# A change to a kernel

A Trainium2 kernel in raw Bass. Each change is traced through the code before it is run; then its result is given, and at the end why.

## The inputs

From the reference program:

~~~python
kernel_name = 'mk_lm_tower_d1_tok_ids768_r4_78b94b'
~~~

The reference program's inputs, by name, type and shape:

~~~text
x: int32 [16, 128]
mask_BS_i1_0: int32 [16, 128]
L0_tok_word_emb: float32 [50257, 192]
L0_tok_pos_emb: float32 [512, 192]
L0_tok_type_emb: float32 [2, 192]
L0_tok_ln_gamma: float32 [192]
L0_tok_ln_beta: float32 [192]
L0_attn_w_qkv: float32 [576, 192]
L0_attn_w_proj: float32 [192, 192]
L0_attn_b_proj: float32 [192]
L0_ffn_Wsc: float32 [192, 4]
L0_ffn_bsc: float32 [4]
L0_ffn_W1c: float32 [4, 192, 768]
L0_ffn_b1c: float32 [4, 768]
L0_ffn_W2c: float32 [4, 768, 192]
L0_ffn_b2c: float32 [4, 192]
L0_ffn_Wsu: float32 [192, 4]
L0_ffn_bsu: float32 [4]
L0_ffn_W1u: float32 [4, 192, 768]
L0_ffn_b1u: float32 [4, 768]
L0_ffn_W2u: float32 [4, 768, 192]
L0_ffn_b2u: float32 [4, 192]
~~~

## The kernel

This version passes the check below. Parts that the changes do not touch are left out, as marked.

~~~python
from contextlib import ExitStack
import concourse.bass as bass
from concourse import mybir
F32 = mybir.dt.float32
F16 = mybir.dt.float16
BF16 = mybir.dt.bfloat16
I32 = mybir.dt.int32
ALU = mybir.AluOpType
ACT = mybir.ActivationFunctionType
AX = mybir.AxisListType.X
ds = bass.ds
P = 128
SEQS = 16
NT = SEQS
N = NT * P
D = 192
# ... lines 17 to 25 left out
E = 4
CAP = N // E
TC = NT + E - 1
TU = (N - CAP) // P + E - 1
TT = TC + TU
EPS = 1e-5
XS = 2.0 ** 11
QS = 2.0 ** 4
VS = 2.0 ** -3
GS = 2.0 ** 6
UN = 1.0 / (XS * XS)
SCORE = HD ** -0.5 / (QS * QS)
TIE = 2.0 ** -28
LOWER = 1.0 - 2.0 ** -24
WE = 2 * F + FC * D
def upto(engine, semaphore, count):
    if not isinstance(count, int) or count > 0:
        engine.wait_ge(semaphore, count)
# ... lines 44 to 48 left out
def clip(count, most):
    return min(count, most) if isinstance(count, int) else count
def within(i, n):
    return not isinstance(i, int) or 0 <= i < n
def build(nc, ids, types, word, pos, type_emb, gamma, beta, wqkvp, b_proj,
          wr, br, wexp, b1, b2, xrows, prow_dram, out):
    with ExitStack() as ctx:
        def sb(name, shape, dt):
            return ctx.enter_context(nc.sbuf_tensor(name, shape, dt))
        def sem(name):
            return ctx.enter_context(nc.semaphore(name))
        ident = sb("ident", [P, P], F32)
        before = sb("before", [P, P], F16)
        ones = sb("ones", [P, P], F16)
        low_rows = sb("low_rows", [P, 1], F32)
# ... lines 64 to 70 stand in the diff
        ids_sb = sb("ids_sb", [P, NT + 1], I32)
        types_sb = sb("types_sb", [P, NT + 1], I32)
        types_f = sb("types_f", [P, NT + 1], F32)
        pos_sb = sb("pos_sb", [P, D], F32)
        ty = sb("ty", [P, 2, D], F32)
        gamma_sb = sb("gamma_sb", [P, D], F32)
        beta_sb = sb("beta_sb", [P, D], F32)
        bproj_sb = sb("bproj_sb", [P, D], F32)
        wr_sb = sb("wr_sb", [P, 2, 2 * E], F32)
        br_sb = sb("br_sb", [P, 2 * E], F32)
        b1_sb = sb("b1_sb", [P, 2 * E, FC], F32)
        b2_sb = sb("b2_sb", [P, 2 * E, D], F32)
        AC = 2 * QC + D + D
        w_hi = sb("w_hi", [P, AC], F16)
        w_lo = sb("w_lo", [P, AC], F16)
        w_mix = sb("w_mix", [P, AC], F16)
        w_tmp = sb("w_tmp", [P, AC], F16)
        stage = sb("stage", [P, 2, WE], F32)
        e_hi = sb("e_hi", [P, 2 * E, WE], F16)
        e_lo = sb("e_lo", [P, 2 * E, WE], F16)
# ... lines 91 to 102 left out
        t_hi = sb("t_hi", [P, 2 * DX], F16)
        t_lo = sb("t_lo", [P, 2 * DX], F16)
        q_low = sb("q_low", [P, QC], F16)
        q_sb = sb("q_sb", [P, 2, QC], F16)
        k_hi = sb("k_hi", [P, 2, QC], F16)
        k_lo = sb("k_lo", [P, 2, QC], F16)
# ... lines 109 to 127 left out
        pmax = sb("pmax", [P, R2], F32)
        eq = sb("eq", [P, R2, E], F32)
        seen = sb("seen", [P, 2, R2], F32)
        oh = sb("oh", [P, R2, E], F16)
        pm_rec = sb("pm_rec", [P, R2], F32)
        scale = sb("scale", [P, R2], F32)
        pm_c = sb("pm_c", [P, NT], F32)
        pmt = sb("pmt", [NT, P], F32)
        prow = sb("prow", [P, N], F32)
        crow = sb("crow", [P, N], F32)
        pml = sb("pml", [NT, P], F32)
        less = sb("less", [P, 2, N], F16)
# ... lines 140 to 142 left out
        ohx = sb("ohx", [P, NT + 1, E], F16)
        tot = sb("tot", [P, E], F32)
        tiles_i = sb("tiles_i", [P, E], I32)
        ends = sb("ends", [P, 3, 2 * E], F32)
        ge = sb("ge", [P, TC, E - 1], F32)
        tile_e = sb("tile_e", [P, TC], F32)
        pos2 = sb("pos2", [P, NT, E], F32)
        pos3 = sb("pos3", [P, NT, E], F32)
        slot = sb("slot", [P, NT], F32)
        slot_i = sb("slot_i", [P, NT], I32)
        slot_hi = sb("slot_hi", [P, NT], I32)
        slot_lo = sb("slot_lo", [P, NT], I32)
        slot_hf = sb("slot_hf", [P, NT], F32)
        slot_lf = sb("slot_lf", [P, NT], F32)
        valid = sb("valid", [P, NT], F32)
        tokv = sb("tokv", [P, NT], F32)
        scv = sb("scv", [P, NT], F32)
        st = stage[:, :, :].rearrange("p a n -> p (a n)")
        oh_s = st[:, 0:N // 2].bitcast(F16).rearrange("p (t s) -> p t s", t=NT)
        at0 = N // 2 + 3 * F
        oh_t = st[:, at0:at0 + NT * TC].rearrange("p (i t) -> p i t", i=NT)
        oh_m = st[:, at0 + NT * TC:at0 + 2 * NT * TC].bitcast(F16).rearrange("p (i a t) -> p i a t", i=NT, a=2)
        inv = sb("inv", [P, 2, TC], F32)
        empty = sb("empty", [P, TC], F32)
        out_f = sb("out_f", [P, TC], F32)
        experts = sb("experts", [1, TT], I32)
        idx_in = sb("idx_in", [P, TT], I32)
        idx_out = sb("idx_out", [P, TT], I32)
        slot_scale = sb("slot_scale", [P, TT], F32)
        now_in = sb("now_in", [P, 2, 1], I32)
        now_out = sb("now_out", [P, 2, 1], I32)
        act = st[:, N // 2:N // 2 + 2 * F].rearrange("p (a f) -> p a f", a=2)
        act_hi = st[:, N // 2 + 2 * F:N // 2 + 3 * F].bitcast(F16).rearrange("p (a f) -> p a f", a=2)
        act_lo = hs[:, 0:F].bitcast(F16).rearrange("p (a f) -> p a f", a=2)
        xg = hs[:, F:F + 2 * DX].rearrange("p (a d) -> p a d", a=2)
        xg_hi = hs[:, F + 2 * DX:F + 3 * DX].bitcast(F16).rearrange("p (a d) -> p a d", a=2)
        xg_lo = hs[:, F + 3 * DX:F + 4 * DX].bitcast(F16).rearrange("p (a d) -> p a d", a=2)
        yb = hs[:, F + 4 * DX:F + 4 * DX + D]
# ... lines 181 to 187 stand in the diff
        s_pm_st, s_pm_ld = [sem("s_pm_st0"), sem("s_pm_st1")], sem("s_pm_ld")
        s_gather, s_scatter = sem("s_gather"), sem("s_scatter")
        s_const, s_pconst, s_types, s_pt = sem("s_const"), sem("s_pconst"), sem("s_types"), sem("s_pt")
        s_dconst = sem("s_dconst")
        s_whi, s_wsplit, s_ehi, s_esplit = sem("s_whi"), sem("s_wsplit"), sem("s_ehi"), sem("s_esplit")
        s_warm = sem("s_warm")
        s_past_dve, s_past_pool, s_past_sp = sem("s_past_dve"), sem("s_past_pool"), sem("s_past_sp")
        s_tsel, s_e0 = sem("s_tsel"), sem("s_e0")
        s_st = [sem(f"s_st{n}") for n in range(3)]
        s_mv = [sem(f"s_mv{n}") for n in range(3)]
        s_ve = [sem(f"s_ve{n}") for n in range(3)]
# ... lines 199 to 202 left out
        s_Q, s_K, s_VY = sem("s_Q"), sem("s_K"), sem("s_VY")
        s_qlow, s_q, s_khi, s_klo = sem("s_qlow"), sem("s_q"), sem("s_khi"), sem("s_klo")
        s_v, s_h2 = sem("s_v"), sem("s_h2")
        s_S = [sem(f"s_S{r}") for r in range(RG)]
        s_max, s_nmax = sem("s_max"), sem("s_nmax")
        s_P = [sem(f"s_P{r}") for r in range(RG)]
        s_PT = [sem(f"s_PT{r}") for r in range(RG)]
        s_PTe = [sem(f"s_PTe{r}") for r in range(RG)]
        s_O, s_rd, s_att = sem("s_O"), sem("s_rd"), sem("s_att")
        s_xn2 = sem("s_xn2")
        s_X2, s_x2t, s_lg = sem("s_X2"), sem("s_x2t"), sem("s_lg")
# ... lines 214 to 220 stand in the diff
        s_XT, s_xhi, s_xlo = sem("s_XT"), sem("s_xhi"), sem("s_xlo")
        s_H = [sem("s_H0"), sem("s_H1")]
        s_g = [sem("s_g0"), sem("s_g1")]
        s_ghi, s_glo = sem("s_ghi"), sem("s_glo")
        s_Y, s_yb, s_y = sem("s_Y"), sem("s_yb"), sem("s_y")
        N_CONST = 8
        wide = lambda t: t.rearrange("p t d -> p (t d)")
        all_hi, all_lo = wide(e_hi[:, :, :]), wide(e_lo[:, :, :])
        def steps(engine, body):
            for i in range(-2, 5):
                body(i, i % 2)
            with engine.Fori(5, NT - 4, 2) as i:
                body(i, 1)
                body(i + 1, 0)
            for i in range(NT - 3, NT + 4):
                body(i, i % 2)
        def has_piece(i):
            return within(i, 4 * E)
        def piece_at(i, par, tensor):
# ... lines 240 to 246 stand in the diff
                    experts[0:1, ds(first, n)], engines=[looked_up], min_val=0, max_val=2 * E - 1,
                    skip_runtime_bounds_check_because="a count of E - 1 comparisons, plus 0 or E")[1]
            def one(t, **kw):
                e = (None, None)
                if looked_up and 0 <= t <= TT:
                    if t in (0, TC):
                        engine.wait_ge(s_route, 1 + (t == TC))
                    first = max(t - 1, 0)
                    found = lookup(first, min(t, TT - 1) - first + 1)
                    e = (found[0] if t > 0 else None, found[-1] if t < TT else None)
                body(t, t % 2, e, **kw)
            def two(t, **kw):
                e = lookup(t - 1, 3) if looked_up else (None, None, None)
                body(t, 0, e[0:2], **kw)
                body(t + 1, 1, e[1:3], **kw)
            for t in range(-2, 4):
                one(t, ranks=True)
            with engine.Fori(4, NT - 1, 2) as t:
                two(t, ranks=True)
            if NT - 1 in after:
                after[NT - 1]()
            for t in range(NT, TC + 1):
                one(t)
                if t in after:
                    after[t]()
            with engine.Fori(TC + 1, TT - 3, 2) as t:
                two(t)
            for t in range(TT - 2, TT + 2):
                one(t)
        block = ctx.enter_context(nc.Block())
        @block.sync
        def _(sp):
            sp.dma_start(ids_sb[:, 0:NT], ids).then_inc(s_ids, 16)
            sp.dma_start(types_sb[:, 0:NT], types).then_inc(s_emb, 16)
            sp.dma_start(wide(ty[:, :, :]), type_emb.broadcast_to([P, 2 * D])).then_inc(s_emb, 16)
            sp.dma_start(pos_sb[:, :], pos).then_inc(s_emb, 16)
            sp.dma_start(st[:, 0:AC], wqkvp[0]).then_inc(s_wqkv, 16)
            sp.dma_start(st[:, AC:2 * AC], wqkvp[1]).then_inc(s_wqkv, 16)
            sp.dma_start(gamma_sb[:, :], gamma.broadcast_to([P, D])).then_inc(s_small, 16)
            sp.dma_start(beta_sb[:, :], beta.broadcast_to([P, D])).then_inc(s_small, 16)
            sp.dma_start(bproj_sb[:, :], b_proj.broadcast_to([P, D])).then_inc(s_small, 16)
            sp.wait_ge(s_word, 16)
            sp.dma_start(wr_sb[:, :, :], wr).then_inc(s_biases, 16)
            sp.dma_start(br_sb[:, :], br.broadcast_to([P, 2 * E])).then_inc(s_biases, 16)
            sp.dma_start(b1_sb[:, :, :], b1).then_inc(s_biases, 16)
# ... lines 292 to 299 stand in the diff
                    alone(sp, s_past_sp)
                    load_piece(i + 1, 1 - par)
                if within(i - 2, NT):
                    b = i - 2
                    sp.wait_ge(s_h2, b + 1)
                    alone(sp, s_past_sp)
                    upto(sp, s_out0, 16 * b)
                    alone(sp, s_past_sp)
                    sp.dma_start(out[ds(b * P, P), :], h2[:, par, :]).then_inc(s_out0, 16)
                    sp.wait_ge(s_xn2, 2 * b + 2)
                    alone(sp, s_past_sp)
                    upto(sp, s_x, 16 * b)
# ... lines 312 to 317 stand in the diff
            for row, (source, ready, to) in enumerate(((pmt, s_pmt, prow), (pml, s_pml, crow))):
                sp.wait_ge(s_pm_st[row], 16)
                sp.dma_start(to[:, :], prow_dram[row:row + 1].broadcast_to([P, N])).then_inc(s_pm_ld, 16)
            sp.wait_ge(s_pm_ld, 32)
        @block.gpsimd
        def _(pool):
            pool.wait_ge(s_ids, 16)
            pool.memset(ids_sb[:, NT:], 0).then_inc(s_pconst, 1)
            pool.memset(types_sb[:, NT:], 0).then_inc(s_pconst, 1)
            pool.memset(minus_half[:, :], -0.5).then_inc(s_const, 1)
# ... lines 328 to 334 left out
            pool.affine_select(out=before[:, :], in_=ones[:, :], compare_op=ALU.is_gt, fill=0.0,
# ... lines 336 to 340 left out
            pool.wait_ge(s_emb, 16 * 3)
            pool.tensor_tensor(pos_sb[:, :], pos_sb[:, :], ty[:, 0, :], ALU.add).then_inc(s_pt, 1)
# ... lines 343 to 347 left out
            def embed(j, par):
                pool.tensor_tensor(we[:, par, :], ty[:, 1, :], types_f[:, ds(j, 1)].broadcast_to([P, D]),
                                   ALU.mult).then_inc(s_tsel, 1)
                pool.tensor_copy(now_in[:, par, :], ids_sb[:, ds(j, 1)]).then_inc(s_now_in, 1)
                pool.wait_ge(s_tsel, j + 1)
                pool.tensor_tensor(we[:, par, :], we[:, par, :], pos_sb[:, :], ALU.add).then_inc(s_e0, 1)
# ... lines 354 to 357 left out
                pool.indirect_dma_start(
                    out=we[:, par, :], out_offset=None, in_=word,
                    in_offset=bass.IndirectOffsetOnAxis(ap=now_in[:, par, :], axis=0),
                    compute_op=ALU.add).then_inc(s_word, 16)
            def rstd_of(n, count):
                pool.wait_ge(s_mv[n], count)
                alone(pool, s_past_pool)
                pool.tensor_scalar(vare[:, n, :], mv[:, n, 1:2], EPS, None, ALU.add).then_inc(s_ve[n], 1)
                if n > 0:
                    pool.tensor_scalar(mneg[:, n, :], mv[:, n, 0:1], -1.0, None, ALU.mult).then_inc(s_mneg[n], 1)
                pool.wait_ge(s_ve[n], count)
                pool.tensor_tensor(rstd[:, n, :], vare[:, n, :], minus_half[:, :], ALU.pow).then_inc(s_rs[n], 1)
            def centred(to, source, n, count, done):
                pool.wait_ge(s_rs[n], count)
                alone(pool, s_past_pool)
                pool.wait_ge(s_mneg[n], count)
                alone(pool, s_past_pool)
                for lo, at in ((0, 0), (P, D)):
                    pool.tensor_scalar(to[:, at:at + D - lo], source[:, lo:], mneg[:, n, :], rstd[:, n, :],
                                       ALU.add, ALU.mult).then_inc(done, 1)
            embed(0, 0)
            pool.wait_ge(s_word, 16)
            embed(1, 1)
            pool.wait_ge(s_small, 16 * 3)
            def body(i, par):
                j = i + 2
                if within(j, NT):
                    rstd_of(0, j + 1)
                    if within(j + 2, NT + 1):
                        pool.wait_ge(s_hg, j + 1)
                        alone(pool, s_past_pool)
                        pool.wait_ge(s_word, 16 * (j + 2))
# ... lines 390 to 395 left out
                    pool.tensor_tensor(wide(hb[:, ds(j % 4, 1), :]), h[:, par, :], bproj_sb[:, :],
                                       ALU.add).then_inc(s_hb, 1)
# ... lines 398 to 405 left out
            pool.iota(iota_s[:, :], pattern=[[1, P]], base=0, channel_multiplier=0,
                      allow_small_or_imprecise_dtypes=True).then_inc(s_const, 1)
            pool.iota(iota_t[:, :], pattern=[[1, TC]], base=0, channel_multiplier=0,
                      allow_small_or_imprecise_dtypes=True).then_inc(s_const, 1)
            pool.iota(token1[:, :], pattern=[[P, NT]], base=1, channel_multiplier=1,
                      allow_small_or_imprecise_dtypes=True).then_inc(s_const, 1)
            pool.affine_select(out=tie[:, :], in_=tie[:, :], compare_op=ALU.is_ge, fill=TIE,
                               base=0, pattern=[[-1, P]], channel_multiplier=1).then_inc(s_dconst, 1)
            pool.wait_ge(s_x, 16 * NT)
            pool.wait_ge(s_word, 16 * (NT + 1))
            pool.wait_ge(s_out0, 16 * NT)
            def tiles(t, par, e, ranks=False):
                g = t + 2
                if within(g, TT):
                    if isinstance(g, int) and g in (0, TC):
                        pool.wait_ge(s_route, 1 + (g == TC))
                    upto(pool, s_gather, 16 * g)
                    pool.tensor_copy(now_in[:, par, :], idx_in[:, ds(g, 1)]).then_inc(s_now_in, 1)
                    pool.wait_ge(s_now_in, NT + 1 + g + 1)
                    upto(pool, s_XT, g - 1)
                    alone(pool, s_past_pool)
                    pool.indirect_dma_start(
                        out=xg[:, par, :], out_offset=None, in_=xrows,
# ... lines 429 to 434 stand in the diff
                    pool.wait_ge(s_y, o + 1)
                    alone(pool, s_past_pool)
                    pool.indirect_dma_start(
                        out=out, out_offset=bass.IndirectOffsetOnAxis(ap=now_out[:, opar, :], axis=0),
                        in_=y[:, opar, :], in_offset=None, bounds_check=N - 1, oob_is_err=False,
                        compute_op=ALU.add).then_inc(s_scatter, 16)
            slot_steps(pool, tiles, {})
            pool.wait_ge(s_scatter, 16 * TT)
        @block.scalar
        def _(act_e):
            act_e.wait_ge(s_wqkv, 32)
            act_e.wait_ge(s_const, 5)
            act_e.activation(w_hi[:, :], st[:, 0:AC], ACT.Copy, scale=XS).then_inc(s_whi, 1)
            act_e.activation(w_tmp[:, :], st[:, AC:2 * AC], ACT.Copy, scale=low_rows[:, :]).then_inc(s_whi, 1)
# ... lines 449 to 451 left out
            def body(i, par):
                def exps(r):
                    if within(i, NT):
                        act_e.wait_ge(s_nmax, 2 * i + r // 2 + 1)
                        upto(act_e, s_PT[r], i)
                        for c in range(CH):
                            ins = act_e.activation(probs[:, r, c, :], bank[:, r, c * P:(c + 1) * P], ACT.Exp,
                                                   bias=negmax[:, r, c:c + 1], scale=SCORE)
# ... lines 460 to 471 left out
                if has_piece(i):
                    act_e.wait_ge(s_exp[par], 8 * (i - par) + 16)
                    to, (a, b) = piece_at(i, par, all_hi), piece_cols[par]
                    if par == 0:
                        act_e.activation(piece_at(i, par, all_hi)[:, 0:F], stage[:, 1, 0:F], ACT.Copy, scale=XS)
                        act_e.activation(piece_at(i, par, all_hi)[:, F:2 * F], stage[:, 1, F:2 * F], ACT.Copy,
                                         scale=low_rows[:, :]).then_inc(s_ehi, 1)
                    else:
                        act_e.activation(to, stage[:, 1, a:b], ACT.Copy, scale=XS).then_inc(s_ehi, 1)
                exps(0)
                exps(1)
                if within(i + 1, NT):
                    act_e.wait_ge(s_K, i + 2)
                    act_e.activation(k_hi[:, 1 - par, :], bank[:, T_BANK, 0:QC], ACT.Copy,
                                     scale=UN * QS).then_inc(s_khi, 1)
                exps(2)
                if within(i + 1, NT):
                    act_e.wait_ge(s_Q, i + 2)
                    upto(act_e, s_q, i + 1)
                    act_e.activation(q_low[:, :], bank[:, Q_BANK, 0:QC], ACT.Copy,
                                     scale=low_heads[:, :]).then_inc(s_qlow, 1)
# ... lines 493 to 496 left out
                if within(i + 2, NT + 3):
# ... lines 498 to 500 left out
                    act_e.activation(t_hi[:, lo:hi], bank[:, T_BANK, lo:hi], ACT.Copy, scale=XS).then_inc(s_Thi, 1)
                evac_pt(3)
            steps(act_e, body)
            act_e.wait_ge(s_r, 3)
            act_e.activation(ex[:, :, :], lg[:, :, :], ACT.Exp).then_inc(s_ex, 1)
            act_e.wait_ge(s_pmT, 1)
            act_e.activation(pmt[:, :], bank[0:NT, 2, 0:P], ACT.Copy).then_inc(s_pmt, 1)
            act_e.activation(q_low[0:1, 0:1], ident[0:1, 0:1], ACT.Gelu).then_inc(s_warm, 1)
            act_e.wait_ge(s_warm, 2)
            def tiles(t, par, e, ranks=False):
                def next_rows():
                    if within(t + 1, TT):
                        act_e.wait_ge(s_XT, t + 2)
                        upto(act_e, s_H[1], t)
                        act_e.activation(xg_hi[:, 1 - par, :], bank[:, 4, 0:DX], ACT.Copy, scale=XS).then_inc(s_xhi, 1)
# ... lines 516 to 521 stand in the diff
                    if within(t, TT):
                        upto(act_e, s_glo, t - 1)
                        for half in range(2):
                            act_e.wait_ge(s_H[half], t + 1)
                            for f in range(half * 3, half * 3 + 3):
                                ins = act_e.activation(
                                    act[:, par, f * P:(f + 1) * P],
                                    bank[:, 2 * par + half, (f % 3) * P:(f % 3 + 1) * P],
                                    ACT.Gelu, bias=b1_sb[:, ds(e[1], 1), f:f + 1].rearrange("p a b -> p (a b)"),
                                    scale=UN)
                            ins.then_inc(s_g[half], 1)
                        act_e.wait_ge(s_g[1], t + 1)
                        upto(act_e, s_Y, t - 1)
                        act_e.activation(act_hi[:, par, :], act[:, par, :], ACT.Copy, scale=GS).then_inc(s_ghi, 1)
                stages(next_rows, this_tile, late(t))
            slot_steps(act_e, tiles, {}, mybir.EngineType.Activation)
        @block.vector
        def _(dve):
            stt = dve.scalar_tensor_tensor
            dve.wait_ge(s_const, 5)
            dve.tensor_scalar(low_heads_i[:, :], low_heads_i[:, :], HD, None, ALU.bitwise_and).then_inc(s_r, 1)
            dve.wait_ge(s_r, 1)
            dve.memset(v_sb[:, :, :, HD:HD + 1], 1.0).then_inc(s_v, 1)
            dve.wait_ge(s_v, 1)
            dve.tensor_scalar(low_heads[:, :], low_heads_i[:, :], UN * QS / HD, None, ALU.mult).then_inc(s_dconst, 1)
            dve.wait_ge(s_whi, 1)
            stt(out=w_lo[:, :], in0=st[:, 0:AC], scalar=XS, in1=w_hi[:, :], op0=ALU.mult,
                op1=ALU.subtract).then_inc(s_wsplit, 1)
            dve.wait_ge(s_whi, 2)
            stt(out=w_mix[:, :], in0=st[:, AC:2 * AC], scalar=XS, in1=w_tmp[:, :], op0=ALU.mult,
                op1=ALU.subtract).then_inc(s_wsplit, 1)
            def bn_stats(n, source, ready, count):
                dve.wait_ge(ready, count)
                alone(dve, s_past_dve)
                dve.bn_stats(out=stats[:, n, :], in_=source).then_inc(s_st[n], 1)
            def bn_aggr(n, count, used, used_count):
                upto(dve, used, used_count)
                alone(dve, s_past_dve)
                dve.wait_ge(s_st[n], count)
                alone(dve, s_past_dve)
                dve.bn_aggr(out=mv[:, n, :], in_=stats[:, n, :]).then_inc(s_mv[n], 1)
            def body(i, par):
                j, k = i + 2, i + 1
                def maxima(r):
                    if within(i, NT):
                        dve.wait_ge(s_S[r], i + 1)
                        dve.tensor_reduce(rawmax[:, r, :], bank[:, r, 0:QC].rearrange("p (c k) -> p c k", c=CH),
                                          AX, ALU.max, negate=True).then_inc(s_max, 1)
                def scaled(r0, r1):
                    if within(i, NT):
                        dve.wait_ge(s_max, RG * i + r1)
                        upto(dve, s_P[r1 - 1], i)
                        dve.tensor_scalar(negmax[:, r0:r1, :], rawmax[:, r0:r1, :], SCORE, None,
                                          ALU.mult).then_inc(s_nmax, 1)
                if within(j, NT):
                    dve.wait_ge(s_mv[0], j + 1)
                    upto(dve, s_h, j)
                    stt(out=hg[:, :], in0=we[:, par, :], scalar=mv[:, 0, 0:1], in1=gamma_sb[:, :],
                        op0=ALU.subtract, op1=ALU.mult).then_inc(s_hg, 1)
                if within(i - 1, NT):
                    dve.wait_ge(s_O, i)
                    o = bank[:, Q_BANK, 0:HEADS * (HD + 1)].rearrange("p (h e) -> p h e", h=HEADS)
                    dve.reciprocal(rden[:, :, :], o[:, :, HD:HD + 1]).then_inc(s_rd, 1)
                if within(i - 1, NT):
                    dve.wait_ge(s_rd, i)
                    dve.wait_ge(s_T, i + 2)
                    for h0, at in ((0, 0), (P // HD, D)):
                        n = HEADS - h0
                        dve.tensor_tensor(att[:, at:at + n * HD].rearrange("p (h e) -> p h e", h=n),
                                          o[:, h0:HEADS, 0:HD], rden[:, h0:HEADS, :].broadcast_to([P, n, HD]),
                                          ALU.mult).then_inc(s_att, 1)
# ... lines 593 to 597 left out
                if within(j, NT):
# ... lines 599 to 602 left out
                    stt(out=h[:, par, :], in0=hg[:, :], scalar=rstd[:, 0, :], in1=beta_sb[:, :],
                        op0=ALU.mult, op1=ALU.add).then_inc(s_h, 1)
# ... lines 605 to 607 left out
                if within(k, NT):
                    upto(dve, s_S[RG - 1], k - 1)
                    dve.wait_ge(s_khi, k + 1)
                    stt(out=k_lo[:, 1 - par, :], in0=bank[:, T_BANK, 0:QC], scalar=UN * QS,
                        in1=k_hi[:, 1 - par, :], op0=ALU.mult, op1=ALU.subtract).then_inc(s_klo, 1)
                if within(j, NT):
                    bn_aggr(1, j + 1, s_xn, 2 * j)
                if within(k, NT):
                    dve.wait_ge(s_qlow, k + 1)
                    stt(out=q_sb[:, 1 - par, :], in0=bank[:, Q_BANK, 0:QC], scalar=UN * QS, in1=q_low[:, :],
                        op0=ALU.mult, op1=ALU.subtract).then_inc(s_q, 1)
                if within(k, NT + 5):
                    dve.wait_ge(s_VY, i + 2)
                if within(k, NT):
                    upto(dve, s_O, i)
                    dve.tensor_scalar(v_sb[:, 1 - par, :, 0:HD],
                                      bank[:, V_BANK, 0:D].rearrange("p (h e) -> p h e", h=HEADS),
                                      UN * VS, None, ALU.mult).then_inc(s_v, 1)
                if within(i - 2, NT):
# ... lines 627 to 629 left out
                    stt(out=h2[:, par, :], in0=bank[:, V_BANK, D:2 * D], scalar=UN / VS,
                        in1=wide(hb[:, ds((i - 2) % 4, 1), :]), op0=ALU.mult, op1=ALU.add).then_inc(s_h2, 1)
                if within(i - 4, NT):
                    dve.tensor_copy(wide(logits[:, ds(i - 4, 1), :]),
# ... lines 634 to 636 left out
                if has_piece(i):
                    dve.wait_ge(s_ehi, i + 1)
                    a, b = piece_cols[par]
                    stt(out=piece_at(i, par, all_lo), in0=stage[:, 1, a:b], scalar=XS,
                        in1=piece_at(i, par, all_hi), op0=ALU.mult, op1=ALU.subtract).then_inc(s_esplit, 1)
                if within(i - 2, NT):
                    bn_aggr(2, i - 1, s_xn2, 2 * (i - 2))
                if within(j + 1, NT):
                    bn_stats(0, we[:, 1 - par, :], s_word, 16 * (j + 2))
                if within(j, NT + 3):
                    dve.wait_ge(s_Thi, i + 3)
                    lo, hi = (0 if within(j, NT) else DX), (2 * DX if within(i - 1, NT) else DX)
                    stt(out=t_lo[:, lo:hi], in0=bank[:, T_BANK, lo:hi], scalar=XS, in1=t_hi[:, lo:hi],
                        op0=ALU.mult, op1=ALU.subtract).then_inc(s_Tlo, 1)
                if within(j + 1, NT):
                    bn_aggr(0, j + 2, s_rs[0], j + 1)
            dve.wait_ge(s_small, 16 * 3)
            bn_stats(0, we[:, 0, :], s_word, 16)
# ... lines 655 to 666 stand in the diff
                                  br_sb[:, :].unsqueeze(1).broadcast_to([P, NT, 2 * E]), ALU.add))
            dve.tensor_reduce(top[:, :], by_router, AX, ALU.max).then_inc(s_rd, 1)
            dve.wait_ge(s_rd, NT + 1)
            own(dve.tensor_tensor(lg[:, :, :], by_router, spread(top[:, :], R2), ALU.subtract))
            dve.wait_ge(s_ex, 1)
            own(dve.tensor_reduce(den[:, :], ex[:, :, :], AX, ALU.add))
            own(dve.reciprocal(rec[:, :], den[:, :]))
            own(dve.tensor_tensor(pr[:, :, :], ex[:, :, :], spread(rec[:, :], R2), ALU.mult))
            own(dve.tensor_reduce(pmax[:, :], pr[:, :, :], AX, ALU.max))
# ... lines 676 to 694 stand in the diff
            def route_in(u):
                if u == 0:
                    dve.tensor_copy(ohx[:, 0:NT, :], oh_r[:, :, 0, :]).then_inc(s_ohx, 1)
                    return
                dve.wait_ge(s_cnt, NT)
                own(dve.tensor_tensor(rank4[:, :, :], bank[:, 6, 0:NT * E].rearrange("p (i e) -> p i e", e=E),
                                      oh_r[:, :, 0, :], ALU.mult))
                own(dve.tensor_reduce(rank[:, :], rank4[:, :, :], AX, ALU.add))
                own(dve.tensor_scalar(dropped[:, :], rank[:, :], float(CAP), None, ALU.is_ge))
                dve.tensor_tensor(ohx[:, 0:NT, :], oh_r[:, :, 1, :], spread(dropped[:, :], NT),
# ... lines 705 to 710 stand in the diff
                own(dve.tensor_scalar(tiles_i[:, :], tiles_i[:, :], 7, None, ALU.logical_shift_right))
# ... lines 712 to 761 stand in the diff
                def next_rows():
                    if within(t + 1, TT):
                        dve.wait_ge(s_xhi, t + 2)
                        stt(out=xg_lo[:, 1 - par, :], in0=bank[:, 4, 0:DX], scalar=XS, in1=xg_hi[:, 1 - par, :],
                            op0=ALU.mult, op1=ALU.subtract).then_inc(s_xlo, 1)
                def this_tile():
                    if ranks and within(t, NT):
                        if isinstance(t, int) and t == 0:
                            dve.wait_ge(s_pm_ld, 32)
                            dve.wait_ge(s_dconst, 2)
                        block = ds(t * P, P)
# ... lines 773 to 779 left out
                        stt(out=less[:, par, block], in0=prow[:, block], scalar=pm_c[:, ds(t, 1)],
                            in1=tie[:, :], op0=ALU.subtract, op1=ALU.is_lt).then_inc(s_less, 1)
                    if within(t - 1, TT):
                        o = t - 1
                        dve.wait_ge(s_Y, o + 1)
                        upto(dve, s_y, o)
                        stt(out=yb[:, :], in0=bank[:, 5, 0:D], scalar=1.0 / (XS * GS),
                            in1=wide(b2_sb[:, ds(e[0], 1), :]), op0=ALU.mult, op1=ALU.add).then_inc(s_yb, 1)
                    if within(t, TT):
                        dve.wait_ge(s_ghi, t + 1)
                        upto(dve, s_Y, t - 1)
                        stt(out=act_lo[:, par, :], in0=act[:, par, :], scalar=GS, in1=act_hi[:, par, :],
                            op0=ALU.mult, op1=ALU.subtract).then_inc(s_glo, 1)
                stages(next_rows, this_tile, late(t))
# ... lines 794 to 803 stand in the diff
            pe.wait_ge(s_const, 5)
            pe.wait_ge(s_wsplit, 2)
            def transposed(b, at, rows):
                pe.transpose(bank[:, b, at:at + P], rows[:, 0:P], ident[:, :])
                return pe.transpose(bank[:, b, at + P:at + DX], rows[:, P:DX], ident[:, :])
            def five(out_ap, terms):
                for n, (lhs, rhs) in enumerate(terms):
                    ins = pe.matmul(out_ap, lhs, rhs, start=(n == 0), stop=(n == 4))
                return ins
            def parts(col, n):
                return w_hi[:, col:col + n], w_lo[:, col:col + n], w_mix[:, col:col + n]
            def body(i, par):
# ... lines 816 to 894 left out
                    upto(pe, s_klo, clip(i + 2, NT))
                    upto(pe, s_Tlo, i + 2)
                    if within(j, NT):
                        pe.wait_ge(s_xn, 2 * j + 2)
                        ins = transposed(T_BANK, 0, xn[:, par, :])
                    if within(i - 1, NT):
                        pe.wait_ge(s_att, 2 * i)
                        ins = transposed(T_BANK, DX, att[:, :])
                    ins.then_inc(s_T, 1)
                weighted(1)
# ... lines 905 to 911 stand in the diff
            def counts(u):
                pe.wait_ge(s_ohx, u + 1)
                at = bank[:, 7, 0:(NT + 1) * E]
                pe.matmul(at, before[:, :], ohx[:, :, :].rearrange("p i e -> p (i e)"), start=True, stop=False)
                for n in range(NT):
                    pe.matmul(bank[:, 7, (n + 1) * E:(NT + 1) * E], ones[:, :],
                              ohx[:, n:n + 1, :].broadcast_to([P, NT - n, E]), start=False, stop=False,
                              skip_group_check=True)
                ins = pe.matmul(at, ones[:, :], ohx[:, NT:, :].broadcast_to([P, NT + 1, E]), start=False, stop=True)
                ins.then_inc(s_pre, 1)
            def invert(u):
                n_t = TC if u == 0 else TU
                pe.wait_ge(s_perm, u + 1)
                at = bank[:, 7, 256:256 + 2 * n_t].rearrange("p (a t) -> p a t", a=2)
                for n in range(NT):
                    ins = pe.matmul(at, oh_s[:, n, :], oh_m[:, n, :, 0:n_t], start=(n == 0), stop=(n == NT - 1))
# ... lines 928 to 931 left out
            pe.wait_ge(s_route, 1)
            pe.wait_ge(s_pmt, 1)
            def tiles(t, par, e, ranks=False):
# ... lines 935 to 940 left out
                def this_tile():
                    if within(t, TT):
# ... lines 943 to 945 left out
                        for half in range(2):
                            upto(pe, s_g[half], t - 1)
                            for f in range(3 * half, 3 * half + 3):
                                def w(src, part, f=f):
                                    return wide(src[:, ds(e[1], 1), part * F + f * P:part * F + (f + 1) * P])
# ... lines 951 to 954 left out
                    if ranks and within(t - 1, NT):
                        b = t - 1
                        first = isinstance(b, int) and b == 0
                        pe.wait_ge(s_less, b + 1)
                        for n in range(NT):
                            ins = pe.matmul(bank[:, 6, n * E:(n + 1) * E], less[:, 1 - par, n * P:(n + 1) * P],
                                            wide(oh[:, ds(2 * b, 1), :]), start=(first and n == 0), stop=False,
                                            skip_group_check=True)
                        ins.then_inc(s_cnt, 1)
                    if within(t - 1, TT):
# ... lines 965 to 967 left out
                        for c in range(FC):
                            ah, al = act_hi[:, 1 - par, c * P:(c + 1) * P], act_lo[:, 1 - par, c * P:(c + 1) * P]
                            cols = slice(2 * F + c * D, 2 * F + (c + 1) * D)
                            wh, wl = wide(e_hi[:, ds(e[0], 1), cols]), wide(e_lo[:, ds(e[0], 1), cols])
# ... lines 972 to 976 left out
            def last_rank():
                b = NT - 1
                pe.wait_ge(s_less, b + 1)
                for n in range(NT):
                    ins = pe.matmul(bank[:, 6, n * E:(n + 1) * E], less[:, b % 2, n * P:(n + 1) * P],
                                    oh[:, 2 * b, :], start=False, stop=True, skip_group_check=True)
                ins.then_inc(s_cnt, 1)
                counts(1)
            slot_steps(pe, tiles, {NT - 1: last_rank, NT + 1: lambda: invert(1)}, mybir.EngineType.PE)
_ORDER = ["ids", "types", "word", "pos", "type_emb", "gamma", "beta", "wqkvp", "b_proj", "wr", "br",
          "wexp", "b1", "b2"]
def kernel(**inputs):
# ... lines 989 to 1017 left out
    laid["b2"] = np.concatenate([a["L0_ffn_b2c"], a["L0_ffn_b2u"]]).reshape(1, 2 * E * D)
# ... lines 1019 to 1024 left out
    args.append(nc.dram_tensor("xrows", (N, DX), mb.dt.float32).ap())
    args.append(nc.dram_tensor("prow_dram", (2, N), mb.dt.float32).ap())
    out = nc.dram_tensor("out_0", (N, D), mb.dt.float32, kind="ExternalOutput").ap()
# ... lines 1028 to 1030 left out
~~~

## The check

Each version is built for the chip and then run in the instruction-level simulator with its race detector on. The run must end, and the outputs must be finite and agree with the reference within bounds. A version can fail by a data race, a semaphore race, a deadlock, NaN or inf, wrong values, a read of memory that it has not written, or a refusal by the build. The simulator fills memory that was never written with NaN and refuses most reads of bytes that still belong to an earlier tile.

## Change 1, to the kernel above

~~~diff
--- before.py
+++ after.py
@@ -64,7 +64,7 @@
         low_heads_i = sb("low_heads_i", [P, 1], I32)
         low_heads = sb("low_heads", [P, 1], F32)
         minus_half = sb("minus_half", [P, 1], F32)
-        iota_s = sb("iota_s", [P, P], F16)
+        iota_s = sb("iota_s", [P, P], F32)
         iota_t = sb("iota_t", [P, TC], F32)
         token1 = sb("token1", [P, NT], F32)
         tie = sb("tie", [P, P], BF16)
@@ -181,7 +181,7 @@
         y = hs[:, F + 4 * DX + D:F + 4 * DX + 3 * D].rearrange("p (a d) -> p a d", a=2)
         bank = ctx.enter_context(nc.psum_tensor("bank", [P, 8, 512], F32))
         V_BANK, X2_BANK, T_BANK, Q_BANK = 4, 5, 6, 7
-        s_ids, s_emb, s_small, s_wqkv, s_biases = sem("s_ids"), sem("s_emb"), sem("s_small"), sem("s_wqkv"), sem("s_biases")
+        s_ids, s_emb, s_small, s_wqkv, s_biases, s_b2 = sem("s_ids"), sem("s_emb"), sem("s_small"), sem("s_wqkv"), sem("s_biases"), sem("s_b2")
         s_exp = [sem("s_exp0"), sem("s_exp1")]
         s_word = sem("s_word")
         s_out0, s_x = sem("s_out0"), sem("s_x")
@@ -214,7 +214,7 @@
         s_r = sem("s_r")
         s_ex = sem("s_ex")
         s_ohx, s_pre, s_perm, s_inv = sem("s_ohx"), sem("s_pre"), sem("s_perm"), sem("s_inv")
-        s_route = sem("s_route")
+        s_route, s_route_out = sem("s_route"), sem("s_route_out")
         s_pmc, s_pmT, s_pmt, s_pml = sem("s_pmc"), sem("s_pmT"), sem("s_pmt"), sem("s_pml")
         s_crow, s_lt, s_less, s_cnt = sem("s_crow"), sem("s_lt"), sem("s_less"), sem("s_cnt")
         s_now_in, s_now_out = sem("s_now_in"), sem("s_now_out")
@@ -240,7 +240,7 @@
             a, b = piece_cols[par]
             return tensor[:, ds((i - par) * (WE // 2) + a, b - a)]
         def late(t):
-            return isinstance(t, int) and t == TC - 1
+            return isinstance(t, int) and t in (0, TC - 1)
         def slot_steps(engine, body, after, looked_up=None):
             def lookup(first, n):
                 return nc.values_load_multi_w_load_instructions(
@@ -292,8 +292,8 @@
             def load_piece(i, par):
                 a, b = piece_cols[par]
                 sp.dma_start(stage[:, 1, a:b], piece_at(i, par, wexp)).then_inc(s_exp[par], 16)
+            sp.wait_ge(s_word, 16 * 2)
             load_piece(0, 0)
-            sp.dma_start(wide(b2_sb[:, :, :]), b2.broadcast_to([P, 2 * E * D])).then_inc(s_biases, 16)
             def body(i, par):
                 if has_piece(i + 1) and not (isinstance(i, int) and i < 0):
                     upto(sp, s_esplit, i)
@@ -312,6 +312,7 @@
                     alone(sp, s_past_sp)
                     sp.dma_start(xrows[ds(b * P, P), :], xn2[:, par, :]).then_inc(s_x, 16)
             steps(sp, body)
+            sp.dma_start(wide(b2_sb[:, :, :]), b2.broadcast_to([P, 2 * E * D])).then_inc(s_b2, 16)
             for row, (source, ready, to) in enumerate(((pmt, s_pmt, prow), (pml, s_pml, crow))):
                 sp.wait_ge(ready, 1)
                 sp.dma_start(prow_dram[row].rearrange("(i p) -> i p", p=P), source[:, :]).then_inc(s_pm_st[row], 16)
@@ -429,6 +430,8 @@
                         in_offset=bass.IndirectOffsetOnAxis(ap=now_in[:, par, :], axis=0)).then_inc(s_gather, 16)
                 o, opar = t - 2, par
                 if within(o, TT):
+                    if isinstance(o, int) and o in (0, TC):
+                        pool.wait_ge(s_route_out, 1 + (o == TC))
                     upto(pool, s_scatter, 16 * o)
                     pool.tensor_copy(now_out[:, opar, :], idx_out[:, ds(o, 1)]).then_inc(s_now_out, 1)
                     pool.wait_ge(s_now_out, o + 1)
@@ -516,6 +519,8 @@
                 def this_tile():
                     if within(t - 2, TT):
                         o = t - 2
+                        if isinstance(o, int) and o in (0, TC):
+                            act_e.wait_ge(s_route_out, 1 + (o == TC))
                         act_e.wait_ge(s_yb, o + 1)
                         upto(act_e, s_scatter, 16 * (o - 1))
                         act_e.activation(y[:, par, :], yb[:, :], ACT.Copy, scale=slot_scale[:, ds(o, 1)]).then_inc(s_y, 1)
@@ -655,12 +660,13 @@
             bn_aggr(0, 1, s_rs[0], 0)
             steps(dve, body)
             count = [1]
-            def own(ins):
-                count[0] += 1
-                ins.then_inc(s_r, 1)
+            def own(*written):
+                for ins in written:
+                    ins.then_inc(s_r, 1)
+                count[0] += len(written)
                 dve.wait_ge(s_r, count[0])
             dve.wait_ge(s_lg, NT)
-            dve.wait_ge(s_biases, 16 * 4)
+            dve.wait_ge(s_biases, 16 * 3)
             by_router = logits[:, :, :].rearrange("p i (r e) -> p (i r) e", r=2)
             spread = lambda t, n: t.unsqueeze(2).broadcast_to([P, n, E])
             own(dve.tensor_tensor(logits[:, :, :], logits[:, :, :],
@@ -676,19 +682,16 @@
             common = pmax[:, :].rearrange("p (i r) -> p i r", r=2)[:, :, 0]
             dve.tensor_copy(pm_c[:, :], common).then_inc(s_pmc, 1)
             own(dve.tensor_tensor(eq[:, :, :], pr[:, :, :], spread(pmax[:, :], R2), ALU.is_equal))
-            own(dve.tensor_copy(oh[:, :, 0], eq[:, :, 0]))
-            seen_at = eq[:, :, 0]
-            for e in range(1, E):
-                own(dve.tensor_tensor(oh[:, :, e], eq[:, :, e], seen_at, ALU.is_gt))
-                if e < E - 1:
-                    own(dve.tensor_tensor(seen[:, e % 2, :], eq[:, :, e], seen_at, ALU.max))
-                    seen_at = seen[:, e % 2, :]
-            dve.wait_ge(s_pmt, 1)
-            dve.tensor_scalar(pml[:, :], pmt[:, :], LOWER, None, ALU.mult).then_inc(s_pml, 1)
-            own(dve.reciprocal(pm_rec[:, :], pmax[:, :]))
-            own(dve.tensor_tensor(scale[:, :], pmax[:, :], pm_rec[:, :], ALU.mult))
-            own(dve.memset(ohx[:, NT, :], 0.0))
-            own(dve.memset(ends[:, :, 0:E], 0.0))
+            own(dve.tensor_copy(oh[:, :, 0], eq[:, :, 0]),
+                dve.tensor_tensor(oh[:, :, 1], eq[:, :, 1], eq[:, :, 0], ALU.is_gt),
+                dve.tensor_tensor(seen[:, 0, :], eq[:, :, 1], eq[:, :, 0], ALU.max),
+                dve.reciprocal(pm_rec[:, :], pmax[:, :]))
+            own(dve.tensor_tensor(oh[:, :, 2], eq[:, :, 2], seen[:, 0, :], ALU.is_gt),
+                dve.tensor_tensor(seen[:, 1, :], eq[:, :, 2], seen[:, 0, :], ALU.max),
+                dve.tensor_tensor(scale[:, :], pmax[:, :], pm_rec[:, :], ALU.mult))
+            own(dve.tensor_tensor(oh[:, :, 3], eq[:, :, 3], seen[:, 1, :], ALU.is_gt),
+                dve.memset(ohx[:, NT, :], 0.0),
+                dve.memset(ends[:, :, 0:E], 0.0))
             dve.wait_ge(s_const, N_CONST)
             oh_r = oh[:, :, :].rearrange("p (i r) e -> p i r e", r=2)
             scale_r = scale[:, :].rearrange("p (i r) -> p i r", r=2)
@@ -705,6 +708,9 @@
                                   ALU.mult).then_inc(s_ohx, 1)
             def route_tiles(u):
                 n_t, t0 = (TC, 0) if u == 0 else (TU, TC)
+                own(dve.tensor_reduce(valid[:, :], ohx[:, 0:NT, :], AX, ALU.add))
+                own(dve.tensor_tensor(tokv[:, :], token1[:, :], valid[:, :], ALU.mult),
+                    dve.tensor_tensor(scv[:, :], scale_r[:, :, u], valid[:, :], ALU.mult))
                 dve.wait_ge(s_pre, u + 1)
                 own(dve.tensor_scalar(tot[:, :], bank[:, 7, NT * E:(NT + 1) * E], float(P - 1), None, ALU.add))
                 own(dve.tensor_copy(tiles_i[:, :], tot[:, :]))
@@ -712,50 +718,44 @@
                 own(dve.tensor_copy(ends[:, 0, E:], tiles_i[:, :]))
                 own(dve.tensor_tensor(ends[:, 1, E:], ends[:, 0, E:], ends[:, 0, E - 1:2 * E - 1], ALU.add))
                 own(dve.tensor_tensor(ends[:, 2, E:], ends[:, 1, E:], ends[:, 1, E - 2:2 * E - 2], ALU.add))
+                pre = bank[:, 7, 0:NT * E].rearrange("p (i e) -> p i e", e=E)
                 own(dve.tensor_tensor(ge[:, 0:n_t, :], iota_t[:, 0:n_t].unsqueeze(2).broadcast_to([P, n_t, E - 1]),
-                                      ends[:, 2, E:2 * E - 1].unsqueeze(1).broadcast_to([P, n_t, E - 1]), ALU.is_ge))
-                own(dve.tensor_reduce(tile_e[:, 0:n_t], ge[:, 0:n_t, :], AX, ALU.add))
-                own(dve.tensor_scalar(experts[0:1, t0:t0 + n_t], tile_e[0:1, 0:n_t], float(E * u), None, ALU.add))
-            def route_slots(u):
-                pre = bank[:, 7, 0:NT * E].rearrange("p (i e) -> p i e", e=E)
-                own(stt(out=pos2[:, :, :], in0=ends[:, 2, E - 1:2 * E - 1].unsqueeze(1).broadcast_to([P, NT, E]),
+                                      ends[:, 2, E:2 * E - 1].unsqueeze(1).broadcast_to([P, n_t, E - 1]), ALU.is_ge),
+                    stt(out=pos2[:, :, :], in0=ends[:, 2, E - 1:2 * E - 1].unsqueeze(1).broadcast_to([P, NT, E]),
                         scalar=float(P), in1=pre, op0=ALU.mult, op1=ALU.add))
-                own(dve.tensor_tensor(pos3[:, :, :], pos2[:, :, :], ohx[:, 0:NT, :], ALU.mult))
-                own(dve.tensor_reduce(slot[:, :], pos3[:, :, :], AX, ALU.add))
-                own(dve.tensor_reduce(valid[:, :], ohx[:, 0:NT, :], AX, ALU.add))
-                own(dve.tensor_copy(slot_i[:, :], slot[:, :]))
-                own(dve.tensor_scalar(slot_hi[:, :], slot_i[:, :], 7, None, ALU.logical_shift_right))
-                own(dve.tensor_scalar(slot_lo[:, :], slot_i[:, :], P - 1, None, ALU.bitwise_and))
-                own(dve.tensor_copy(slot_hf[:, :], slot_hi[:, :]))
-                own(dve.tensor_copy(slot_lf[:, :], slot_lo[:, :]))
-                own(dve.tensor_tensor(tokv[:, :], token1[:, :], valid[:, :], ALU.mult))
-                own(dve.tensor_tensor(scv[:, :], scale_r[:, :, u], valid[:, :], ALU.mult))
+                own(dve.tensor_reduce(tile_e[:, 0:n_t], ge[:, 0:n_t, :], AX, ALU.add),
+                    dve.tensor_tensor(pos3[:, :, :], pos2[:, :, :], ohx[:, 0:NT, :], ALU.mult))
+                own(dve.tensor_scalar(experts[0:1, t0:t0 + n_t], tile_e[0:1, 0:n_t], float(E * u), None, ALU.add),
+                    dve.tensor_reduce(slot[:, :], pos3[:, :, :], AX, ALU.add))
             def route_one_hots(u):
                 n_t = TC if u == 0 else TU
+                own(dve.tensor_copy(slot_i[:, :], slot[:, :]))
+                own(dve.tensor_scalar(slot_hi[:, :], slot_i[:, :], 7, None, ALU.logical_shift_right),
+                    dve.tensor_scalar(slot_lo[:, :], slot_i[:, :], P - 1, None, ALU.bitwise_and))
+                own(dve.tensor_copy(slot_hf[:, :], slot_hi[:, :]),
+                    dve.tensor_copy(slot_lf[:, :], slot_lo[:, :]))
                 own(dve.tensor_tensor(oh_t[:, :, 0:n_t], slot_hf[:, :].unsqueeze(2).broadcast_to([P, NT, n_t]),
-                                      iota_t[:, 0:n_t].unsqueeze(1).broadcast_to([P, NT, n_t]), ALU.is_equal))
-                own(dve.tensor_tensor(oh_m[:, :, 0, 0:n_t], oh_t[:, :, 0:n_t],
-                                      tokv[:, :].unsqueeze(2).broadcast_to([P, NT, n_t]), ALU.mult))
-                own(dve.tensor_tensor(oh_m[:, :, 1, 0:n_t], oh_t[:, :, 0:n_t],
-                                      scv[:, :].unsqueeze(2).broadcast_to([P, NT, n_t]), ALU.mult))
-                for n in range(NT):
-                    ins = dve.tensor_scalar(oh_s[:, n, :], iota_s[:, :], slot_lf[:, n:n + 1], None, ALU.is_equal)
+                                      iota_t[:, 0:n_t].unsqueeze(1).broadcast_to([P, NT, n_t]), ALU.is_equal),
+                    dve.tensor_tensor(oh_s[:, :, :], slot_lf[:, :].unsqueeze(2).broadcast_to([P, NT, P]),
+                                      iota_s[:, :].unsqueeze(1).broadcast_to([P, NT, P]), ALU.is_equal))
+                for a, value in enumerate((tokv, scv)):
+                    ins = dve.tensor_tensor(oh_m[:, :, a, 0:n_t], oh_t[:, :, 0:n_t],
+                                            value[:, :].unsqueeze(2).broadcast_to([P, NT, n_t]), ALU.mult)
                 ins.then_inc(s_perm, 1)
             def route_out(u):
                 n_t, t0 = (TC, 0) if u == 0 else (TU, TC)
                 dve.wait_ge(s_inv, u + 1)
                 own(dve.tensor_copy(inv[:, :, 0:n_t],
                                     bank[:, 7, 256:256 + 2 * n_t].rearrange("p (a t) -> p a t", a=2)))
-                own(dve.tensor_scalar(empty[:, 0:n_t], inv[:, 0, 0:n_t], 0.0, float(2 * N), ALU.is_equal, ALU.mult))
+                dve.tensor_scalar(idx_in[:, t0:t0 + n_t], inv[:, 0, 0:n_t], -1.0, 0.0, ALU.add,
+                                  ALU.max).then_inc(s_route, 1)
+                own(dve.tensor_scalar(empty[:, 0:n_t], inv[:, 0, 0:n_t], 0.0, float(2 * N), ALU.is_equal, ALU.mult),
+                    dve.tensor_copy(slot_scale[:, t0:t0 + n_t], inv[:, 1, 0:n_t]))
                 own(stt(out=out_f[:, 0:n_t], in0=inv[:, 0, 0:n_t], scalar=-1.0, in1=empty[:, 0:n_t],
                         op0=ALU.add, op1=ALU.add))
-                own(dve.tensor_copy(idx_out[:, t0:t0 + n_t], out_f[:, 0:n_t]))
-                own(dve.tensor_copy(slot_scale[:, t0:t0 + n_t], inv[:, 1, 0:n_t]))
-                dve.tensor_scalar(idx_in[:, t0:t0 + n_t], inv[:, 0, 0:n_t], -1.0, 0.0, ALU.add,
-                                  ALU.max).then_inc(s_route, 1)
+                dve.tensor_copy(idx_out[:, t0:t0 + n_t], out_f[:, 0:n_t]).then_inc(s_route_out, 1)
             route_in(0)
             route_tiles(0)
-            route_slots(0)
             route_one_hots(0)
             route_out(0)
             def tiles(t, par, e, ranks=False):
@@ -794,10 +794,8 @@
             def second_in():
                 route_in(1)
                 route_tiles(1)
-            def second_out():
-                route_one_hots(1)
-                route_out(1)
-            slot_steps(dve, tiles, {NT - 1: second_in, NT: lambda: route_slots(1), NT + 1: second_out},
+            dve.wait_ge(s_b2, 16)
+            slot_steps(dve, tiles, {NT - 1: second_in, NT: lambda: route_one_hots(1), NT + 1: lambda: route_out(1)},
                        mybir.EngineType.DVE)
         @block.tensor
         def _(pe):
@@ -905,7 +903,7 @@
                 transposes(3)
                 weighted(2)
                 weighted(3)
-            pe.wait_ge(s_biases, 16 * 4)
+            pe.wait_ge(s_biases, 16 * 3)
             steps(pe, body)
             pe.wait_ge(s_pmc, 1)
             pe.transpose(bank[0:NT, 2, 0:P], pm_c[:, :], ident[:, :]).then_inc(s_pmT, 1)
~~~

### Trace

**Step 1. The diff, hunk by hunk.**
- `iota_s` F16 → F32, [P, P].
- New semaphores `s_b2` and `s_route_out`.
- `late(t)`: true at t = 0 as well as TC - 1.
- SP: `wait_ge(s_word, 32)` before `load_piece(0, 0)`; the `b2_sb` load moves after `steps` and increments `s_b2`.
- Pool: waits `s_route_out` at o = 0 and TC before reading `idx_out`.
- ScalarE: the same wait before reading `slot_scale`.
- VectorE: `own` takes several instructions; `s_biases` 64 → 48.
- VectorE: the `oh`, `seen`, `pm_rec`, `scale` chain is grouped; the `s_pmt` wait and the `pml` write are removed.
- VectorE: `valid`, `tokv`, `scv` move to the head of `route_tiles`.
- VectorE: slots and one-hots regrouped, `oh_s` in one instruction; `route_out` signals `idx_in` early and `idx_out` on `s_route_out`.
- VectorE: waits `s_b2` 16 before `slot_steps`; callbacks rearranged.
- PE: `s_biases` 64 → 48.

**Step 2. `iota_s`.** The buffer gains 256 bytes per partition, which is small growth. Pool's `iota` writes the same name, counted in `s_const`, and VectorE waits `s_const` for `N_CONST` = 8 before the route. The comparison is F32 against F32 (`slot_lf`), with F16 output into SBUF. Both inputs are broadcast views of [P, NT, P] and start at partition 0, so the quadrant warning for two SBUF inputs does not apply.

**Step 3. Does the new SP wait stall the start?** `wait_ge(s_word, 32)` needs two gathers. Pool runs `embed(0, 0)`, waits `s_word` 16, then `embed(1, 1)`. These need `s_ids` and `s_emb`, whose loads SP has issued earlier. Lines 354 to 357 are left out; the printed ones need nothing that SP issues later. No cycle is visible.

**Step 4. `s_biases` and `s_b2`.** Remaining increments on `s_biases` are `wr`, `br` and `b1`, 48 in all, and both waits ask for 48. `s_b2` gets 16 from one DMA. VectorE waits for it before the first `yb` read of `b2_sb`. SP issues that DMA right after `steps`, ahead of the row loop, so this wait can be met.

**Step 5. The new `own` and `s_r`.** `count` starts at 1. The logits `own` makes 2 and the `lg` one makes 3, which matches ScalarE's `wait_ge(s_r, 3)`. A group of four then raises both the count and the semaphore by 4. Are group members independent? In the first, `oh[1]`, `seen[0]` and `pm_rec` read only `eq` and `pmax`, which earlier `own` calls have waited for. In the second, `seen[0]` and `pm_rec` come from the completed first group. The third reads `seen[1]`. These hold.

**Step 6. Who writes `pml` now?** The removed lines were `dve.wait_ge(s_pmt, 1)` and `dve.tensor_scalar(pml[:, :], pmt[:, :], LOWER, ...).then_inc(s_pml, 1)`. The new hunk has no replacement, and no other hunk writes `pml`. SP still loops over `((pmt, s_pmt, prow), (pml, s_pml, crow))` with `sp.wait_ge(ready, 1)`. On the second trip it waits `s_pml` ≥ 1 with no printed increment. Both broadcast loads come after that loop, so `s_pm_ld` stays at 0, and VectorE's `dve.wait_ge(s_pm_ld, 32)` at t = 0 cannot be met. On the printed lines this is a hang. It is reached only when VectorE enters `slot_steps`, so what runs earlier must still be checked.

**Step 7. The moved `valid`, first trip u = 0.** `route_in(0)` issues `dve.tensor_copy(ohx[:, 0:NT, :], oh_r[:, :, 0, :]).then_inc(s_ohx, 1)` and returns. That is not an `own`, so VectorE does not wait for it. `route_tiles(0)` follows directly, and its first instruction is `own(dve.tensor_reduce(valid[:, :], ohx[:, 0:NT, :], AX, ALU.add))`.

Does anything between the two order the write before the read? The wait inside `own` comes after the reduce. `dve.wait_ge(s_pre, u + 1)` also comes after it. In the old code the reduce stood in `route_slots`, behind `s_pre`: PE raises `s_pre` only after `pe.wait_ge(s_ohx, u + 1)` and the matmuls, so the copy had completed. That order is gone.

Does queue order serve? The Trainium skill's Vector engine page says the drain between two VectorE instructions does not make a read after a write safe without a semaphore; it gives measured stale reads of the tail. Here NT × E = 64 elements per partition are written and all read by the next instruction. The preceding `own` covers `oh[3]` and the two memsets, not this copy. This is an unordered read after write over 64 F16 elements of `ohx`.

The trip u = 1 repeats it: the `ohx` product increments `s_ohx`, and the reduce follows with no wait.

**Step 8. Remaining route dependences.** `tokv` and `scv` follow `own(valid)`. `pos2` reads bank 7 after `s_pre`; PE writes the inverse at columns 256 onward only after `s_perm`. `pos3` follows the group with `pos2`, `slot` follows `pos3`, and `slot_i` follows `slot`. The two `oh_m` writes follow the group with `oh_t` and `oh_s`. Only the second carries `s_perm`. Whether that covers the first rests on in-order completion: the PSUM page gives VectorE a strict FIFO queue, which is issue order. This is a lesser question than step 7.

**Step 9. `route_out`.** `idx_in` is signalled on `s_route`, yet `experts` was completed by `own` before. `slot_scale` completes under `own` before `idx_out` is issued, so `s_route_out` covers both readers. Pool waits at o = 0 (t = 2) and o = TC. With u = 1 at t = NT + 1, the second increment precedes o = TC at t = TC + 2 = 21, where TC = 19. The consumers are ordered.

**Step 10. `late(0)`.** The body of `stages` is left out, so its order at t = 0 cannot be traced here.

**Step 11. Weighing.** Two faults stand. The hang on `s_pml` is certain on the printed lines, but it shows only after VectorE has gone through `route_out(0)`. None of the waits before that point (`s_ex`, `s_const`, `s_pre`, `s_inv` among them) depends on `s_pml`. The unordered `ohx` read in `route_tiles(0)` is also on every schedule, is met earlier in VectorE's stream, and is what a race detector looks for. The forecast is a data race on `ohx`, with the hang as the main alternative.

Verdict before the run: it fails with a data race (chance of passing: 3 in 100).

### Result

The version failed with a data race.

~~~text
RaceCondition: Single-core race (core 0)
READ(ohx) without proper synchronization with prior op WRITE(ohx) which is DVE instruction #412, but this READ is only synchronized with DVE instructions through #411.
Prior Instruction I-3419 : DVE TensorCopy wait:S[s_const]>=8 out=[dt.float16@ohx_set:[[68, 128], [1, 64]]] in=[dt.float16@oh_set:[[128, 128], [8, 16], [1, 4]]]  update:S[s_ohx]++1
Current Instruction I-3420 : DVE TensorReduce out=[dt.float32@valid_set:[[16, 128], [1, 16]]] in=[dt.float16@ohx_set:[[68, 128], [4, 16], [1, 4]]] op=AluOpType.add axis=AxisListType.X  update:S[s_r]++1
~~~

## Trying a fix

Step 7 found it: I-3420, the `valid` reduce, reads `ohx` behind I-3419 (#412), while only #411 is covered. A `s_ohx` wait at the head of `route_tiles` serves both trips. Step 6's lost `pml` producer is restored too, otherwise SP hangs on `s_pml`.

~~~diff
--- before.py
+++ after.py
@@ -693,4 +693,6 @@
                 dve.memset(ohx[:, NT, :], 0.0),
                 dve.memset(ends[:, :, 0:E], 0.0))
+            dve.wait_ge(s_pmt, 1)
+            dve.tensor_scalar(pml[:, :], pmt[:, :], LOWER, None, ALU.mult).then_inc(s_pml, 1)
             dve.wait_ge(s_const, N_CONST)
             oh_r = oh[:, :, :].rearrange("p (i r) e -> p i r e", r=2)
@@ -709,4 +711,5 @@
             def route_tiles(u):
                 n_t, t0 = (TC, 0) if u == 0 else (TU, TC)
+                dve.wait_ge(s_ohx, u + 1)
                 own(dve.tensor_reduce(valid[:, :], ohx[:, 0:NT, :], AX, ALU.add))
                 own(dve.tensor_tensor(tokv[:, :], token1[:, :], valid[:, :], ALU.mult),
~~~

`s_ohx` reaches `u + 1` only when the copy or product has written `ohx`, so both reduces are ordered. The `pml` write lets SP store the second row and raise `s_pm_ld` to 32; `s_pmt` itself needs only `s_pmc`, `s_pmT` and `s_r` at 3, all raised earlier. No count on `s_r` changes. The main risk left is `late(0)`, whose order in `stages` is not printed, or a race later in the route that this one hid. Chance of passing: 83 in 100.

The patched version passed the check.

The run confirms that both repairs pass together; neither was tested alone, and the patched version was not run on a chip. The patch cures the fault: `valid` waits for its writer but still precedes the `s_pre` wait. It gives up only the removed `s_pmt` wait, now back.

## Why change 1 failed

The Trainium skill's Vector engine page gives the rule: the drain between two VectorE instructions does not make a read after a write safe. Before the change the `valid` reduce stood behind `s_pre`, which PE raises only after waiting for `s_ohx`. The page measured stale tails on trn2 with other instructions than this reduce, so a chip may be exposed too. The second rule: every awaited semaphore needs its increment, and removing `pml` removed the one on `s_pml`.

The trace in hindsight. The forecast of the change was right, for the right cause. Step 7 decided it, and its count of 64 agrees with `[1, 64]`.

Step 9 is false in one point: it says that Pool waits on `s_route_out` at o = TC. That is t = 21, which lies inside `engine.Fori(TC + 1, TT - 3, 2)`, where `o` is not a Python int. `isinstance(o, int)` is then false, so neither Pool nor ScalarE emits that wait; only the one at o = 0 is emitted. Step 1 has the same slip in its Pool and ScalarE items. The patched version keeps this code. On the printed lines, the order at o = TC comes from other waits: ScalarE's wait on `s_yb`, which VectorE raises for that tile after `route_out(1)` in its queue, and Pool's earlier waits on `s_y`. The slip did not bear on the forecast.

Step 6 named a second fault, the missing `pml` write. The first run stopped at the race, so the hang was never shown by a run. The patched version restores the `s_pmt` wait and the `pml` write with its `s_pml` increment. Step 7's u = 1 race did not show in a run either; the new wait at `u + 1` covers it.

Steps 3 and 10 rested partly on left-out lines. Step 8's doubt about the first `oh_m` write is not settled for a chip by the pass.

To carry over. When an instruction is moved ahead of a semaphore wait, find which earlier writes that wait ordered, including writes on the same VectorE queue, and check that some wait, direct or through another engine, or an explicit drain still orders each writer before the moved read. When a block is removed, search for waits on the semaphore it incremented.
